# Narrower per-tile row window with padded one-hot width, and many more groups on the dense path

A Trainium2 kernel in raw Bass, reviewed for correctness before it was run.

## The reference

~~~python
import numpy as np
import jax
import jax.numpy as jnp
def _softmax(x, axis=-1):
    return jax.nn.softmax(x, axis=axis)
def _gelu(x):
    return jax.nn.gelu(x, approximate=True)
def _silu(x):
    return jax.nn.silu(x)
def _sigmoid(x):
    return jax.nn.sigmoid(x)
def _layernorm(x, axis=-1, eps=1e-05):
    m = jnp.mean(x, axis=axis, keepdims=True)
    v = jnp.var(x, axis=axis, keepdims=True)
    return (x - m) / jnp.sqrt(v + eps)
def _scatter_add(tgt, idx, src, axis=0):
    return tgt.at[idx].add(src)
def _segment_sum(src, seg, n):
    return jax.ops.segment_sum(src, seg, n)
kernel_name = 'mk_gnn_preln_d2_gnn_r8_8cc54d'
def setup_inputs(seed: int=0):
    np.random.seed(seed)
    _w = jnp.asarray
    def _rec_inputs():
        import jax
        import jax.numpy as jnp
        _gk = jax.random.key(seed)
        x = -0.000202 + 1 * jax.random.normal(jax.random.fold_in(_gk, 1), (12500, 64), jnp.float32)
        _s = jax.random.randint(jax.random.fold_in(_gk, 2), (100000,), 0, 12500, jnp.int32)
        _d = jax.random.randint(jax.random.fold_in(_gk, 3), (100000,), 0, 12500, jnp.int32)
        _loop = jnp.arange(12500, dtype=jnp.int32)
        src = jnp.concatenate([_s, _d, _loop])
        dst = jnp.concatenate([_d, _s, _loop])
        _o = jnp.argsort(dst, stable=True)
        src = src[_o]
        dst = dst[_o]
        edge_attr_64 = -8.16379e-05 + 0.999858 * jax.random.normal(jax.random.fold_in(_gk, 12), (212500, 64), jnp.float32)
        return (x, src, dst, edge_attr_64)
    x, src, dst, edge_attr_64 = _rec_inputs()
    def _L0_gnn_setup():
        import jax, jax.numpy as jnp
        import numpy as np
        N_NODES = 12500
        N_EDGES = 200000
        EMB = 64
        BN_EPS = 1e-05
        key = jax.random.key(seed)
        ks = jax.random.split(key, 8)
        node_feats = jax.random.normal(ks[0], (N_NODES, EMB), dtype=jnp.float32)
        edge_feats = jax.random.normal(ks[1], (N_EDGES, EMB), dtype=jnp.float32)
        src = jax.random.randint(ks[2], (N_EDGES,), 0, N_NODES, dtype=jnp.int32)
        dst = jax.random.randint(ks[3], (N_EDGES,), 0, N_NODES, dtype=jnp.int32)
        lim1 = 1.0 / np.sqrt(EMB)
        lim2 = 1.0 / np.sqrt(2 * EMB)
        W1 = jax.random.uniform(ks[4], (EMB, 2 * EMB), minval=-lim1, maxval=lim1, dtype=jnp.float32)
        b1 = jax.random.uniform(ks[5], (2 * EMB,), minval=-lim1, maxval=lim1, dtype=jnp.float32)
        W2 = jax.random.uniform(ks[6], (2 * EMB, EMB), minval=-lim2, maxval=lim2, dtype=jnp.float32)
        b2 = jax.random.uniform(ks[7], (EMB,), minval=-lim2, maxval=lim2, dtype=jnp.float32)
        bn_gamma = jnp.ones((EMB,), dtype=jnp.float32)
        bn_beta = jnp.zeros((EMB,), dtype=jnp.float32)
        return {'node_feats': node_feats, 'edge_feats': edge_feats, 'src': src, 'dst': dst, 'W1': W1, 'b1': b1, 'W2': W2, 'b2': b2, 'bn_gamma': bn_gamma, 'bn_beta': bn_beta}
    _L0_gnn_all = _L0_gnn_setup()
    _L0_gnn_in = {k: v for k, v in _L0_gnn_all.items() if k in ('W1', 'b1', 'W2', 'b2', 'bn_gamma', 'bn_beta')}
    del _L0_gnn_all
    def _L1_gnn_setup():
        import jax, jax.numpy as jnp
        import numpy as np
        N = 12500
        E = 200000
        IN_C = 64
        HID_C = 64
        OUT_C = 64
        GW = 0.8
        EPS = 1e-05
        def _gcn_conv(x, W, b, src, dst, enorm, n):
            xw = x @ W
            msg = xw[src] * enorm[:, None]
            out = jax.ops.segment_sum(msg, dst, num_segments=n)
            return out + b
        key = jax.random.key(seed)
        ks = jax.random.split(key, 8)
        node_features = jax.random.normal(ks[0], (N, IN_C), dtype=jnp.float32)
        edges = jax.random.randint(ks[1], (2, E), 0, N, dtype=jnp.int64)
        s1 = 1.0 / np.sqrt(IN_C)
        s2 = 1.0 / np.sqrt(HID_C)
        W1 = jax.random.uniform(ks[2], (IN_C, HID_C), jnp.float32, -s1, s1)
        b1 = jnp.zeros((HID_C,), jnp.float32)
        W2 = jax.random.uniform(ks[3], (HID_C, OUT_C), jnp.float32, -s2, s2)
        b2 = jnp.zeros((OUT_C,), jnp.float32)
        ln_w = jnp.ones((1,), jnp.float32)
        ln_b = jnp.zeros((1,), jnp.float32)
        return {'node_features': node_features, 'edges': edges, 'W1': W1, 'b1': b1, 'W2': W2, 'b2': b2, 'ln_w': ln_w, 'ln_b': ln_b}
    _L1_gnn_all = _L1_gnn_setup()
    _L1_gnn_in = {k: v for k, v in _L1_gnn_all.items() if k in ('W1', 'b1', 'W2', 'b2', 'ln_w', 'ln_b')}
    del _L1_gnn_all
    return {'x': x, 'src': src, 'dst': dst, 'edge_attr_64': edge_attr_64, 'L0_gnn_W1': _L0_gnn_in['W1'], 'L0_gnn_b1': _L0_gnn_in['b1'], 'L0_gnn_W2': _L0_gnn_in['W2'], 'L0_gnn_b2': _L0_gnn_in['b2'], 'L0_gnn_bn_gamma': _L0_gnn_in['bn_gamma'], 'L0_gnn_bn_beta': _L0_gnn_in['bn_beta'], 'L1_gnn_W1': _L1_gnn_in['W1'], 'L1_gnn_b1': _L1_gnn_in['b1'], 'L1_gnn_W2': _L1_gnn_in['W2'], 'L1_gnn_b2': _L1_gnn_in['b2'], 'L1_gnn_ln_w': _L1_gnn_in['ln_w'], 'L1_gnn_ln_b': _L1_gnn_in['ln_b']}
def reference(x, src, dst, edge_attr_64, L0_gnn_W1, L0_gnn_b1, L0_gnn_W2, L0_gnn_b2, L0_gnn_bn_gamma, L0_gnn_bn_beta, L1_gnn_W1, L1_gnn_b1, L1_gnn_W2, L1_gnn_b2, L1_gnn_ln_w, L1_gnn_ln_b):
    import jax
    import jax.numpy as jnp
    def _L0_gnn_ref(node_feats, edge_feats, src, dst, W1, b1, W2, b2, bn_gamma, bn_beta):
        import jax, jax.numpy as jnp
        import numpy as np
        N_NODES = 12500
        N_EDGES = 200000
        EMB = 64
        BN_EPS = 1e-05
        n_nodes = node_feats.shape[0]
        msg = node_feats[src] + edge_feats
        agg = jax.ops.segment_sum(msg, dst, num_segments=n_nodes)
        h = jax.nn.relu(agg @ W1 + b1) @ W2 + b2
        mean = jnp.mean(h, axis=0)
        var = jnp.mean(jnp.square(h - mean), axis=0)
        h = (h - mean) * jax.lax.rsqrt(var + BN_EPS) * bn_gamma + bn_beta
        return h
    def _L1_gnn_ref(node_features, edges, W1, b1, W2, b2, ln_w, ln_b):
        import jax, jax.numpy as jnp
        import numpy as np
        N = 12500
        E = 200000
        IN_C = 64
        HID_C = 64
        OUT_C = 64
        GW = 0.8
        EPS = 1e-05
        def _gcn_conv(x, W, b, src, dst, enorm, n):
            xw = x @ W
            msg = xw[src] * enorm[:, None]
            out = jax.ops.segment_sum(msg, dst, num_segments=n)
            return out + b
        n = node_features.shape[0]
        loops = jnp.arange(n, dtype=edges.dtype)
        src = jnp.concatenate([edges[0], loops])
        dst = jnp.concatenate([edges[1], loops])
        deg = jax.ops.segment_sum(jnp.ones_like(dst, dtype=node_features.dtype), dst, num_segments=n)
        dis = jnp.where(deg > 0, jax.lax.rsqrt(deg), 0.0)
        enorm = dis[src] * dis[dst]
        h = jax.nn.relu(_gcn_conv(node_features, W1, b1, src, dst, enorm, n))
        x = GW * h + (1.0 - GW) * h
        x = jax.nn.relu(_gcn_conv(x, W2, b2, src, dst, enorm, n))
        mean = jnp.mean(x)
        var = jnp.mean((x - mean) ** 2)
        x = (x - mean) * jax.lax.rsqrt(var + EPS) * ln_w + ln_b
        return x
    edge_index = jnp.stack([src, dst])
    h = jnp.maximum(_layernorm(x, axis=-1), 0.0)
    x = x + _L0_gnn_ref(h, edge_attr_64, src, dst, L0_gnn_W1, L0_gnn_b1, L0_gnn_W2, L0_gnn_b2, L0_gnn_bn_gamma, L0_gnn_bn_beta)
    h = jnp.maximum(_layernorm(x, axis=-1), 0.0)
    x = x + _L1_gnn_ref(h, edge_index, L1_gnn_W1, L1_gnn_b1, L1_gnn_W2, L1_gnn_b2, L1_gnn_ln_w, L1_gnn_ln_b)
    return x
_drawn_inputs = setup_inputs
def setup_inputs(seed=0):
    import zlib
    import numpy as np
    out = dict(_drawn_inputs(seed))
    spreads = {'L0_gnn_bn_gamma': (1.0, 0.2),
     'L0_gnn_bn_beta': (0.0, 0.1),
     'L1_gnn_b1': (0.0, 0.1),
     'L1_gnn_b2': (0.0, 0.1)}
    factors = {'L0_gnn_b1': 6.486, 'L0_gnn_b2': 8.0}
    for name, (base, spread) in spreads.items():
        noise = np.random.default_rng([zlib.crc32(name.encode()), seed]).standard_normal(out[name].shape)
        drawn = base * np.exp(spread * noise) if base else spread * noise
        out[name] = jnp.asarray(drawn.astype(out[name].dtype))
    for name, factor in factors.items():
        out[name] = (out[name] * factor).astype(out[name].dtype)
    return out
~~~

## The kernel before

This version passed the check below.

Parts that the change does not touch are left out, as marked.

~~~python
from contextlib import ExitStack
import concourse.bass as bass
from concourse import mybir
ALU = mybir.AluOpType
ACT = mybir.ActivationFunctionType
F32 = mybir.dt.float32
I32 = mybir.dt.int32
F16 = mybir.dt.float16
BF16 = mybir.dt.bfloat16
X = mybir.AxisListType.X
ds = bass.ds
P = 128
F = 64
HID = 128
PN = 125
W = 128
NT = 10
VR = 12
NSLOT = 4
NEDGE = 4
NS = 2
NOH = 3
LAG = 11
DENSE = (4, 5, 5)
EPS = 1e-05
MAGIC = 12582912.0
GW = 0.8
class Sem:
    def __init__(self, handle):
        self.h = handle
        self.n = 0
    def inc(self, ins, by=1):
        ins.then_inc(self.h, by)
        self.n += by
        return (self.h, self.n)
def kernel_body(nc, x, src, dst, edge, W01, b01, W02, b02, gamma, beta,
                          W11, b11, W12, b12, ln_w, ln_b, out):
    N = x.shape[0]
    E = src.shape[0]
    J = N // PN
    G = E // (P * NT)
    R = (E - G * P * NT) // 2
    assert N == J * PN and 1 < R <= P and E == G * P * NT + 2 * R
    NG = G + 1
    JF = J * F
    dense = [min(d, G) for d in DENSE]
    DM = max(dense)
    DG = min(dense)
    DT = DM * NT
    VJ = VR * J
    KC = 4 * J
    assert KC <= 512 and VR == 12 and NT * VR <= P and VJ <= 2048
    pe, act, dve, pool, sp = nc.tensor, nc.scalar, nc.vector, nc.gpsimd, nc.sync
    def wait(eng, *points):
        for h, n in points:
            eng.wait_ge(h, n)
    with ExitStack() as ctx:
        def sb(name, shape, dt=F32):
            return ctx.enter_context(nc.sbuf_tensor(name, shape, dt))
        def sem(name):
            return Sem(ctx.enter_context(nc.semaphore(name)))
        def dram(name, shape):
            return nc.dram_tensor(name, shape, F32, kind="Internal").ap()
        tables = [dram(f"table{k}", [N, F]) for k in range(3)]
        deg_dram = dram("deg_dram", [1, N])
        x1_dram = dram("x1_dram", [N, F])
        o_A = [3 * J * F // 2, 3 * J * F // 2 + P * J // 2]
        o_oh = o_A[1] + P * J // 2
        o_ob = o_oh + NOH * VJ // 2
        o_g = o_ob + NT * PN
        o_e = o_g + NSLOT * NT * F
        o_S = o_e + NEDGE * NT * (F + 1)
        o_v = o_S + NS * NT * W
        AR = o_v + 2 * (F + W)
        acc = sb("acc", [P, N + W])
        arena = sb("arena", [P, AR])
        X1 = arena[:, 0:JF]
        H = arena[:, o_A[0]:o_A[0] + JF]
        C = arena[:, o_A[1]:o_A[1] + JF]
        mean = arena[:, o_v:o_v + J]
        var = arena[:, o_v + J:o_v + 2 * J]
        pst = arena[:, o_e:o_e + (J + 7) // 8 * F].rearrange("p (c f) -> p c f", f=F)
        assert JF == P * J // 2 and 2 * J <= AR - o_v
        srcT = sb("srcT", [P, NT, G - DG], I32)
        relT = sb("relT", [P, NT, G])
        keyT = sb("keyT", [P, DT])
        hibT = sb("hibT", [P, DT])
        rowT = sb("rowT", [P, DM])
        iota16 = sb("iota16", [P, VJ], F16)
        mt = sb("mt", [P, 4])
        src_l = sb("src_l", [P, 2], I32)
        dst_l = sb("dst_l", [P, 2], I32)
        dstb_l = sb("dstb_l", [P, 1], I32)
        rel_l = sb("rel_l", [P, 5])
        base = sb("base", [1, NG], I32)
        iota_i = sb("iota_i", [P, W], I32)
        iota = sb("iota", [P, W])
        rowid = sb("rowid", [P, 1], I32)
        rowf = sb("rowf", [P, 1])
        ident = sb("ident", [P, P])
        ones = sb("ones", [P, P])
        w01 = sb("w01", [F, HID])
        w02 = sb("w02", [HID, F])
        w11 = sb("w11", [F + 1, F])
        w12 = sb("w12", [F + 1, F])
        w12a = sb("w12a", [F, F])
        w12b = sb("w12b", [F + 1, F])
        b01c = sb("b01c", [HID, 1])
        rows = sb("rows", [P, 3, F])
        lnwb = sb("lnwb", [P, 2])
        dis = sb("dis", [P, J])
        dis2 = sb("dis2", [P, J])
        st = sb("st", [P, 4, F])
        sc = sb("sc", [P, 8])
        epst = sb("epst", [P, 1])
        mm = sb("mm", [P, 16])
        flag = sb("flag", [1, 1], I32)
        g_src = sb("g_src", [P, NT], I32)
        g_dst = sb("g_dst", [P, NT], I32)
        g_cur = sb("g_cur", [P, NT])
        psum = ctx.enter_context(nc.psum_tensor("psum", [P, 8, 512], F32))
        ps_b = [psum[:, 3 * i:3 * i + 3, :] for i in range(2)]
        ps_v = psum[:, 6, 0:3 * F]
        ps_g = psum[:, 7, 0:W]
        ps_t = [psum[:, i, :] for i in range(2)]
        ps_h = [psum[:, 3 + i, :] for i in range(2)]
        ps_s = psum[:, 6, :]
        Xs = arena[:, 0:o_A[0]].bitcast(BF16).rearrange("p (j s f) -> p j s f", s=3, f=F)
        A = [arena[:, o:o + P * J // 2].bitcast(BF16) for o in o_A]
        def part(o, k, n):
            return arena[:, o + k * n:o + (k + 1) * n]
        def oh(k):
            return part(o_oh, k, VJ // 2).bitcast(F16)
        def ob(k):
            return part(o_ob, k, NT * PN // 2).bitcast(F16).rearrange("p (t b) -> p t b", b=PN)
        def gbuf(k):
            return part(o_g, k, NT * F).rearrange("p (t f) -> p t f", f=F)
        def ebuf(k):
            return part(o_e, k, NT * (F + 1)).rearrange("p (t f) -> p t f", f=F + 1)
        def sbuf(k):
            return part(o_S, k, NT * W).rearrange("p (t w) -> p t w", w=W)
        def vbuf(k):
            return part(o_v, k, F + W)
        s_c = sem("s_c")
        s_in = [sem(f"s_in{i}") for i in range(6)]
        s_v = sem("s_v")
        s_a = sem("s_a")
        s_p = sem("s_p")
        s_k = sem("s_k")
        s_tab = sem("s_tab")
        s_deg = sem("s_deg")
        s_out = sem("s_out")
        s_gat = [sem(f"s_gat{i}") for i in range(NSLOT)]
        s_edg = [sem(f"s_edg{i}") for i in range(NEDGE)]
        s_oh = sem("s_oh")
        s_bld = sem("s_bld")
        s_ev = sem("s_ev")
        s_app = sem("s_app")
        s_fld = sem("s_fld")
        s_pre = sem("s_pre")
        s_sq = sem("s_sq")
        s_x1 = sem("s_x1")
        s_S = sem("s_S")
        s_mm = sem("s_mm")
        s_add = sem("s_add")
        s_pass = sem("s_pass")
        t_src = sem("t_src")
        t_dst = sem("t_dst")
        t_edg = sem("t_edg")
        t_gat = sem("t_gat")
        t_gd = sem("t_gd")
        t_cur = sem("t_cur")
        t_S = sem("t_S")
        t_mm = sem("t_mm")
        t_add = sem("t_add")
        t_end = sem("t_end")
        def V(ins):
            p = s_v.inc(ins)
            wait(dve, p)
            return p
        edge_g = edge[0:G * P * NT, :].rearrange("(g p t) f -> g p t f", p=P, t=NT)
        edge_r = edge[G * P * NT:E, :].rearrange("(p t) f -> p t f", t=2)
        src_g = src[0:G * P * NT].rearrange("(g p t) -> g p t", p=P, t=NT)
        dst_g = dst[0:G * P * NT].rearrange("(g p t) -> g p t", p=P, t=NT)
        src_r = src[G * P * NT:E].rearrange("(p t) -> p t", t=2)
        dst_r = dst[G * P * NT:E].rearrange("(p t) -> p t", t=2)
        blocks = [(b, min(P, G - b)) for b in range(0, G, P)]
        NB = len(blocks)
        EG = P * NT
        def raw(k, b, r):
            return acc[0:r, (k * NB + b) * EG:(k * NB + b + 1) * EG]
        tblocks = [(b, min(P, DT - b)) for b in range(0, DT, P)]
        TB = len(tblocks)
        o_raw = 2 * NB * EG
        def raw_t(k, b, r):
            o = o_raw + (k * TB + b) * P
            return acc[0:r, o:o + P]
        assert o_raw + 2 * TB * P <= N + W and o_oh + 2 * NB * EG + 5 * TB * P + P <= o_v
        xv = x.rearrange("(p j) f -> p (j f)", p=PN)
        for k, a in ((0, dst), (1, src)):
            for b, (g0, r) in enumerate(blocks):
                rows_d = a[g0 * EG:(g0 + r) * EG].rearrange("(g e) -> g e", e=EG)
                p_raw = s_in[k].inc(sp.dma_start(raw(k, b, r).bitcast(I32), rows_d), 16)
            for b, (t0, r) in enumerate(tblocks):
                rows_d = a[t0 * P:(t0 + r) * P].rearrange("(g e) -> g e", e=P)
                p_raw = s_in[k].inc(sp.dma_start(raw_t(k, b, r).bitcast(I32), rows_d), 16)
            if k == 0:
                p_dst = p_raw
            else:
                p_src = p_raw
        NCH = 4
        JC = J // NCH if J % NCH == 0 else J
        NCH = J // JC
        p_x = []
        for c in range(NCH):
            s = s_in[2] if c == 0 else sem(f"s_xc{c}")
            p_x.append(s.inc(act.dma_start(X1[0:PN, c * JC * F:(c + 1) * JC * F],
                                           xv[:, c * JC * F:(c + 1) * JC * F]), 16))
        s_in[3].inc(sp.dma_start(base[0:1, 0:G], dst[0:G * EG].rearrange("(g e) -> e g", e=EG)[0:1, :],
                                allow_slow_non_contiguous=True), 16)
        s_in[3].inc(sp.dma_start(base[0:1, G:NG], dst[G * EG:G * EG + 1].rearrange("(a b) -> a b", a=1)), 16)
        s_in[3].inc(sp.dma_start(src_l[0:R, :], src_r), 16)
        s_in[3].inc(sp.dma_start(dst_l[0:R, :], dst_r), 16)
        p_small = s_in[3].inc(sp.dma_start(
            dstb_l[0:R, :], dst[G * EG:G * EG + 1].rearrange("(a b) -> a b", a=1).broadcast_to([R, 1])), 16)
        for t, a in ((w01[:, :], W01), (w02[:, :], W02), (w11[0:F, :], W11), (w12[0:F, :], W12),
                     (w11[F:F + 1, :], b11.rearrange("(a b) -> a b", a=1)),
                     (w12b[F:F + 1, :], b12.rearrange("(a b) -> a b", a=1))):
            s_in[4].inc(sp.dma_start(t, a), 16)
        s_in[4].inc(sp.dma_start(b01c[:, :], b01.rearrange("(a b) -> a b", b=1)), 16)
        for i, a in enumerate((b02, gamma, beta)):
            s_in[4].inc(sp.dma_start(rows[:, i, :], a.rearrange("(a b) -> a b", a=1).broadcast_to([P, F])), 16)
        for i, a in enumerate((ln_w, ln_b)):
            p_w = s_in[4].inc(sp.dma_start(lnwb[:, i:i + 1], a.rearrange("(a b) -> a b", a=1).broadcast_to([P, 1])), 16)
        p_i0 = s_k.inc(pool.iota(iota_i[:, :], pattern=[[1, W]], base=0, channel_multiplier=0))
        p_i1 = s_k.inc(pool.iota(rowid[:, :], pattern=[[0, 1]], base=0, channel_multiplier=1))
        iota_w = C[:, 0:VJ].bitcast(I32)
        p_i1 = s_k.inc(pool.iota(iota_w[:, :], pattern=[[1, VJ]], base=0, channel_multiplier=0))
        wait(dve, p_i1)
        p_i16 = V(dve.tensor_copy(iota16[:, :], iota_w))
        V(dve.tensor_copy(iota[:, :], iota_i[:, :]))
        V(dve.tensor_copy(rowf[:, :], rowid[:, :]))
        p_id = V(dve.tensor_scalar(ident[:, :], iota[:, 0:P], rowf[:, 0:1], None, ALU.is_equal))
        V(dve.memset(epst[:, :], EPS))
        V(dve.memset(mm[:, :], 0.0))
        p_ones = V(dve.memset(ones[:, :], 1.0))
        relf = [part(o_oh, b, EG)[0:r] for b, (g0, r) in enumerate(blocks)]
        srcf = [part(o_oh, NB + b, EG)[0:r] for b, (g0, r) in enumerate(blocks)]
        o_t = o_oh + 2 * NB * EG
        def tile_f(k):
            return part(o_t, k, TB * P)
        rowf_g = part(o_t + 5 * TB * P, 0, P)
        wait(dve, p_dst)
        for b, (g0, r) in enumerate(blocks):
            V(dve.tensor_copy(relf[b], raw(0, b, r).bitcast(I32)))
            V(dve.tensor_copy(mm[0:r, 15:16], relf[b][:, 0:1]))
            V(dve.tensor_scalar(relf[b], relf[b], mm[0:r, 15:16], None, ALU.subtract))
            V(dve.tensor_reduce(mm[0:r, 4 * b:4 * b + 1], relf[b], X, ALU.max))
            V(dve.tensor_reduce(mm[0:r, 4 * b + 1:4 * b + 2], relf[b], X, ALU.min))
        wait(dve, p_src)
        for b, (g0, r) in enumerate(blocks):
            p_raw2 = V(dve.tensor_copy(srcf[b], raw(1, b, r).bitcast(I32)))
        tdst, tsrc, tkey, tb, tq_ = (tile_f(i) for i in range(5))
        V(dve.memset(mt[:, :], 0.0))
        for b, (t0, r) in enumerate(tblocks):
            c0, c1 = b * P, (b + 1) * P
            V(dve.tensor_copy(tdst[0:r, c0:c1], raw_t(0, b, r).bitcast(I32)))
            V(dve.tensor_copy(tsrc[0:r, c0:c1], raw_t(1, b, r).bitcast(I32)))
            V(dve.tensor_copy(mt[0:r, 0:1], tdst[0:r, c0:c0 + 1]))
            V(dve.tensor_scalar(tdst[0:r, c0:c1], tdst[0:r, c0:c1], mt[0:r, 0:1], None, ALU.subtract))
            V(dve.tensor_reduce(mt[0:r, 1:2], tdst[0:r, c0:c1], X, ALU.max))
            V(dve.tensor_reduce(mt[0:r, 2:3], tdst[0:r, c0:c1], X, ALU.min))
            V(dve.tensor_scalar(mt[0:r, 1:2], mt[0:r, 1:2], float(W - VR), None, ALU.add))
            V(dve.tensor_tensor(mm[0:r, 4:5], mm[0:r, 4:5], mt[0:r, 1:2], ALU.max))
            V(dve.tensor_tensor(mm[0:r, 5:6], mm[0:r, 5:6], mt[0:r, 2:3], ALU.min))
            a, q = tsrc[0:r, c0:c1], tq_[0:r, c0:c1]
            V(dve.tensor_scalar(q, a, 1.0 / J, 0.5 / J - 0.5, ALU.mult, ALU.add))
            V(dve.tensor_scalar(q, q, MAGIC, None, ALU.add))
            V(dve.tensor_scalar(tb[0:r, c0:c1], q, MAGIC, None, ALU.subtract))
            V(dve.scalar_tensor_tensor(out=q, in0=tb[0:r, c0:c1], scalar=-float(J), in1=a,
                                       op0=ALU.mult, op1=ALU.add))
            p_tile = V(dve.scalar_tensor_tensor(out=tkey[0:r, c0:c1], in0=tdst[0:r, c0:c1], scalar=float(J),
                                                in1=q, op0=ALU.mult, op1=ALU.add))
        V(dve.memset(rowf_g, 0.0))
        NRB = [(g0, min(r, DM - g0)) for g0, r in blocks if g0 < DM]
        assert len(NRB) == 1
        rD = NRB[0][1]
        p_rows = V(dve.tensor_tensor(
            rowf_g[0:rD, 0:NT * VR].rearrange("p (t r) -> p t r", r=VR),
            relf[0][0:rD, 0:EG:P].rearrange("p (t a) -> p t a", a=1).broadcast_to([rD, NT, VR]),
            iota[0:rD, 0:VR].rearrange("p (a r) -> p a r", a=1).broadcast_to([rD, NT, VR]), ALU.add))
        wait(dve, p_small)
        V(dve.tensor_copy(rel_l[0:R, 0:2], dst_l[0:R, :]))
        V(dve.tensor_copy(rel_l[0:R, 4:5], dstb_l[0:R, :]))
        V(dve.tensor_scalar(rel_l[0:R, 2:4], rel_l[0:R, 0:2], rel_l[0:R, 4:5], None, ALU.subtract))
        V(dve.tensor_copy(mm[0:R, 12:14], rel_l[0:R, 2:4]))
        V(dve.tensor_reduce(mm[:, 14:15], mm[:, 0:14], X, ALU.max))
        V(dve.tensor_reduce(mm[:, 15:16], mm[:, 0:14], X, ALU.min))
        V(dve.tensor_scalar(mm[:, 0:1], mm[:, 14:15], float(W - 1), None, ALU.is_gt))
        V(dve.tensor_scalar(mm[:, 1:2], mm[:, 15:16], 0.0, None, ALU.is_lt))
        p_f = V(dve.tensor_tensor(mm[:, 2:3], mm[:, 0:1], mm[:, 1:2], ALU.add))
        tq = []
        k = 0
        free = {}
        nt_b = 512 // G if G < 512 else 1
        nt_b = min(nt_b, NT)
        for what, mats in (("src", srcf), ("rel", relf)):
            for t0 in range(0, NT, nt_b):
                n = min(nt_b, NT - t0)
                pt = ps_t[k % 2]
                wait(pe, p_raw2, p_id, *([free[k - 2]] if k >= 2 else []))
                for i in range(n):
                    for b, (g0, r) in enumerate(blocks):
                        last = pe.transpose(pt[:, i * G + g0:i * G + g0 + r],
                                            mats[b][:, t0 + i:EG:NT], ident[0:r, 0:r])
# ... lines 316 to 351 left out
        p_zero = V(dve.memset(acc[:, :], 0.0))
        engines = [pe, act, dve, pool, sp]
        for eng in engines:
            wait(eng, p_flag)
        fv = nc.values_load(flag[0:1, 0:1], engines=[e.engine for e in engines], min_val=0, max_val=1)
        def bc_f(t, j0, j1):
            return t[0:PN, j0:j1].rearrange("p (j a) -> p j a", a=1).broadcast_to([PN, j1 - j0, F])
        def v3(t, j0, j1):
            return t[0:PN, j0 * F:j1 * F].rearrange("p (j f) -> p j f", f=F)
        def norm_table(k, ready, scale):
            done, part_b = [], []
            for c in range(NCH):
# ... lines 364 to 370 left out
                else:
                    wait(pool, p)
                    p = s_k.inc(pool.tensor_tensor(v3(H, j0, j1), v3(X1, j0, j1), bc_f(mean, j0, j1),
                                                   ALU.subtract))
                wait(act, p)
# ... lines 376 to 383 left out
            for c in range(NCH):
# ... lines 385 to 393 left out
                s_tab.inc(sp.dma_start(tables[k].rearrange("(p j) f -> p (j f)", p=PN)[:, j0 * F:j1 * F],
                                       H[0:PN, j0 * F:j1 * F]), 16)
            return done
        def split_table(ready):
            for c in range(NCH):
# ... lines 399 to 401 left out
                for i in range(3):
# ... lines 403 to 408 left out
                    src_t = C
            return p
        turn = {"S": 0, "g": 0, "w": 0}
        point = {}
        def jobs_of(nt, gb, eb):
            jobs = [(eb, t, F + 1) for t in range(nt)] if eb is not None else []
            if gb is not None:
                jobs[1:1] = [(gb, t, F) for t in range(nt)]
            return jobs
        def run_jobs(ps, jobs, S, parts, row=None):
            n = len(jobs) + (row is not None)
# ... lines 420 to 422 left out
            for i, job in enumerate(order):
# ... lines 424 to 426 left out
                else:
                    buf, t, m = job
                    last = pe.matmul(ps[0:m, :], buf[0:parts, t, 0:m], S[0:parts, t, :], start=a, stop=z)
            return last
        def fast_pass(k):
            rows_a = F + 1 if k == 0 else F
            D = dense[k]
# ... lines 434 to 442 left out
            while wins or gl:
                at = (q + 1) * span / (n_uses + 1)
                q += 1
                if wins and (wins[0][0] <= at or not gl):
                    ready_at, i = wins.pop(0)
                    events.append((max(at, ready_at), 2, "win", i))
# ... lines 449 to 460 left out
            def shape(u):
                return (P, NT) if u[1] < G else (R, 2)
            def make_S(upto):
                while made["S"] < min(upto, len(order_s)):
# ... lines 465 to 469 left out
                    if g < G:
                        rel = relT[:, :, g:g + 1].broadcast_to([P, NT, W])
                        it = iota[:, :].rearrange("p (a w) -> p a w", a=1).broadcast_to([P, NT, W])
                        ins = dve.tensor_tensor(sbuf(n % NS), rel, it, ALU.is_equal)
                    else:
                        rel = rel_l[0:R, 2:4].rearrange("p (t a) -> p t a", a=1).broadcast_to([R, 2, W])
                        it = iota[0:R, :].rearrange("p (a w) -> p a w", a=1).broadcast_to([R, 2, W])
                        ins = dve.tensor_tensor(sbuf(n % NS)[0:R, 0:2, :], rel, it, ALU.is_equal)
                    point["S", n] = s_S.inc(ins)
            def gather(upto):
                while made["g"] < min(upto, len(order_g)):
# ... lines 481 to 484 left out
                    if ("gfree", n - NSLOT) in point:
                        wait(pool, point["gfree", n - NSLOT])
                    for t in range(nt):
                        idx = srcT[:, t, g - DG:g - DG + 1] if g < G else src_l[0:R, t:t + 1]
                        point["gat", n] = s_gat[n % NSLOT].inc(pool.indirect_dma_start(
                            out=gbuf(n % NSLOT)[0:parts, t, :], out_offset=None, in_=tables[k],
                            in_offset=bass.IndirectOffsetOnAxis(ap=idx, axis=0)), 16)
            def load_edges(upto):
                while k == 0 and made["e"] < min(upto, len(uses)):
                    n = made["e"]
                    g = uses[n][1]
                    made["e"] += 1
                    if n >= NEDGE:
                        wait(sp, point["efree", n - NEDGE])
                    if g < G:
                        d = sp.dma_start(ebuf(n % NEDGE)[:, :, 0:F], edge_g[g])
                    else:
                        d = sp.dma_start(ebuf(n % NEDGE)[0:R, 0:2, 0:F], edge_r)
                    point["edg", n] = s_edg[n % NEDGE].inc(d, 16)
            pend = None
            now = want = 0
            def settle(s=None):
                nonlocal pend
                if pend is not None and (s is None or s >= pend[3]):
                    add(*pend[0:2])
                    make_S(pend[2])
                    pend = None
            def add(w, g):
                wait(dve, point["mm", w])
                if ("add", w - 1) in point:
                    wait(dve, point["add", w - 1])
                b = dve.value_load(base[0:1, g:g + 1], min_val=0, max_val=N - 1)
                win = acc[0:rows_a, ds(b, W)]
                point["add", w] = s_add.inc(dve.tensor_tensor(win, win, ps_g[0:rows_a, :], ALU.add))
            def make_ob(i):
                if i < D:
                    if ("bld", k, i * NT - NT - 1) in point:
                        wait(dve, point["bld", k, i * NT - NT - 1])
                    src_v = hibT[:, i * NT:(i + 1) * NT].rearrange("p (t a) -> p t a", a=1)
                    it = iota16[:, 0:PN].rearrange("p (a b) -> p a b", a=1).broadcast_to([P, NT, PN])
                    point["ob", i] = s_oh.inc(dve.tensor_tensor(ob(i % 2), src_v.broadcast_to([P, NT, PN]), it,
                                                                ALU.is_equal))
            def make_oh(s):
                if s < steps:
                    if s >= NOH:
                        wait(dve, point["bld", k, s - NOH])
                    point["oh", s] = s_oh.inc(dve.tensor_scalar(oh(s % NOH), iota16[:, :], keyT[:, s:s + 1], None,
                                                                ALU.is_equal))
            def step(s):
                i, t = s // NT, s % NT
                if t == 4:
                    make_ob(i + 1)
                make_oh(s + NOH - 1)
                if s - LAG - 1 >= 0 and (s - LAG) % NT == 0:
                    fold((s - LAG - 1) // NT)
                settle(s)
                if s < steps:
                    wait(pe, point["oh", s])
                    if t == 0:
                        wait(pe, point["ob", i])
                    if s >= 2:
                        wait(pe, point["ev", s - 2])
                    for c in range(3):
                        last = pe.matmul(ps_b[s % 2][0:PN, c, 0:KC], ob(i % 2)[:, t, :],
                                         oh(s % NOH)[:, c * KC:(c + 1) * KC], start=True, stop=True)
                    point["bld", k, s] = s_bld.inc(last)
                a = s - LAG
                if 0 <= a < steps:
                    ai, at = a // NT, a % NT
                    if at == 0:
                        wait(pe, point["ev", ai * NT + NT - 1])
                        if ai >= 1:
                            wait(pe, point["fold", ai - 1])
                    for j in range(at * J // NT, (at + 1) * J // NT):
                        last = pe.matmul(ps_v, A[ai % 2][0:PN, j:(P - 1) * J + j + 1:J],
                                         Xs[0:PN, j, :, :], start=(j == 0), stop=(j == J - 1))
                    if at == NT - 1:
                        point["app", ai] = s_app.inc(last)
                if s < steps:
                    wait(act, point["bld", k, s])
                    if t == 0 and i >= 2:
                        wait(act, point["app", i - 2])
                    point["ev", s] = s_ev.inc(act.copy(
                        A[i % 2][0:PN, t * VJ:(t + 1) * VJ].rearrange("p (c k) -> p c k", c=3),
                        ps_b[s % 2][0:PN, :, 0:KC]))
            def fold(i):
                if i >= D:
                    return
                wait(dve, point["app", i])
                if i >= 2:
                    wait(dve, point["win", i - 2])
                v = vbuf(i % 2)
                point["fold", i] = s_fld.inc(dve.tensor_reduce(
                    v[:, 0:F], ps_v.rearrange("p (s f) -> p f s", s=3), X, ALU.add))
                point["row", i] = s_fld.inc(dve.tensor_scalar(
                    v[:, F:F + W], iota[:, :], rowT[:, i:i + 1], None, ALU.is_equal))
            def use(u):
                nonlocal pend, want
                kind, g = u
                parts, nt = shape(u)
                n_e, w = seq_e[u], seq_w[u]
                settle()
                if u in seq_s:
                    wait(pe, point["S", seq_s[u]])
                S = sbuf(seq_s[u] % NS) if u in seq_s else None
                gb = row = eb = None
                if k == 0:
                    eb = ebuf(n_e % NEDGE)
                if kind == "win":
                    wait(pe, point["row", g])
                    row = vbuf(g % 2)
                    if k == 0:
                        wait(pe, point["edg", n_e])
                elif k == 0:
                    wait(dve, point["gat", seq_g[u]], point["edg", n_e])
                    p = s_pre.inc(dve.tensor_tensor(eb[0:parts, 0:nt, 0:F], eb[0:parts, 0:nt, 0:F],
                                                    gbuf(seq_g[u] % NSLOT)[0:parts, 0:nt, :], ALU.add))
                    point["gfree", seq_g[u]] = p
                    wait(pe, p)
                else:
                    wait(pe, point["gat", seq_g[u]])
                    gb = gbuf(seq_g[u] % NSLOT)
                if w > 0:
                    wait(pe, point["add", w - 1])
                last = run_jobs(ps_g, jobs_of(nt, gb, eb), S, parts, row)
                p = s_mm.inc(last)
                point["mm", w] = p
                if kind == "win":
                    point["win", g] = p
                elif k > 0:
                    point["gfree", seq_g[u]] = p
                if u in seq_s:
                    point["Sfree", seq_s[u]] = p
                    want = order_s.index(u) + 1 + NS
                if kind == "gat":
                    gather(order_g.index(u) + 1 + NSLOT)
                if k == 0:
                    point["efree", n_e] = p
                    load_edges(n_e + 1 + NEDGE)
                pend = (w, g, want, now + 2)
            gather(NSLOT)
            load_edges(NEDGE)
            make_ob(0)
            for s in range(NOH - 1):
                make_oh(s)
            make_S(NS)
            for _, _, kind, v in events:
                if kind == "step":
                    step(v)
                    now = v
                else:
                    use((kind, v))
            settle()
            wait(dve, point["add", turn["w"] + len(uses) - 1])
            turn["S"] += len(s_uses)
            turn["g"] += len(order_g)
            turn["w"] += len(uses)
        def take(eng, s, n=1):
            eng.wait_ge(s.h, n)
            eng.sem_clear(s.h)
        def slow_group(k, g, parts, nt):
# ... lines 646 to 655 left out
            if k == 0:
                sp.dma_start(ebuf(0)[0:parts, 0:nt, 0:F], e).then_inc(t_edg.h, 16)
            take(pool, t_src, 16)
            for t in range(nt):
                pool.indirect_dma_start(
                    out=gbuf(0)[0:parts, t, :], out_offset=None, in_=tables[k],
                    in_offset=bass.IndirectOffsetOnAxis(ap=g_src[0:parts, t:t + 1], axis=0)).then_inc(t_gat.h, 16)
            pool.wait_ge(t_gat.h, 16 * nt)
            pool.dma_reset(range(t_gat.h.num, t_gat.h.num + 1))
            pool.sem_clear(t_gat.h)
            pool.sem_inc(t_gd.h, 1)
            take(dve, t_dst, 16)
            dve.tensor_copy(g_cur[0:parts, 0:nt], g_dst[0:parts, 0:nt]).then_inc(t_cur.h, 1)
# ... lines 669 to 672 left out
            with nc.Fori(0, (N + W - 1) // W, 1, engines=[pe.engine, dve.engine]) as w:
                cur = g_cur[0:parts, 0:nt].rearrange("p (t a) -> p t a", a=1).broadcast_to([parts, nt, W])
                it = iota[0:parts, :].rearrange("p (a w) -> p a w", a=1).broadcast_to([parts, nt, W])
                dve.tensor_tensor(sbuf(0)[0:parts, 0:nt, :], cur, it, ALU.is_equal).then_inc(t_S.h, 1)
                take(pe, t_S)
# ... lines 678 to 694 left out
        def run_pass(k, acc_ready, ready):
            tab = (s_tab.h, s_tab.n)
            wait(pool, p_srcT, p_small, p_t, tab)
            wait(sp, p_t)
            for q in range(2):
# ... lines 700 to 710 left out
            for q in range(2):
                p = V(dve.memset(A[q][0:PN, NT * VJ:P * J], 0.0))
            wait(pe, p_xs, p)
            wait(act, p)
# ... lines 715 to 719 left out
            wait(dve, p)
            return p
        done = norm_table(0, p_x, None)
        p_acc = run_pass(0, p_zero, done)
# ... lines 724 to 727 left out
        def bc_row(t, n):
            return t.rearrange("p (a f) -> p a f", a=1).broadcast_to([PN, n, F])
        wait(sp, p_acc)
        p_xr = s_x1.inc(sp.dma_start(X1[0:PN, :], xv), 16)
        wait(pool, p_xr, p_w)
        p_xb = s_k.inc(pool.tensor_tensor(v3(X1, 0, J), v3(X1, 0, J), bc_row(rows[0:PN, 2, :], J), ALU.add))
        acc_j = acc[:, 0:N].rearrange("f (p j) -> f j p", j=J)
        wait(pe, p_w, p_acc)
# ... lines 736 to 738 left out
        JH = 4
        assert J % 2 == 0
        chunks = [(j, min(J, j + JH)) for j in range(0, J, JH)]
        hid, up, freed = {}, {}, {}
# ... lines 743 to 753 left out
        for c, (j0, j1) in enumerate(chunks):
# ... lines 755 to 757 left out
            wait(pe, hid[c])
            if c % 2 == 0 and c >= 4:
                wait(pe, freed[c // 2 - 2])
            for j in range(j0, j1):
# ... lines 762 to 772 left out
        NP = c // 2 + 1
        def node_sum(n, *terms):
# ... lines 775 to 778 left out
            wait(dve, p)
            return p
        def partials():
            V(dve.tensor_reduce(st[0:PN, 3, :], pst[0:PN, 0:NP, :].rearrange("p c f -> p f c"), X, ALU.add))
# ... lines 783 to 802 left out
        NP = NCH
# ... lines 804 to 819 left out
        def self_loops(ready):
            freed = {}
            accv = acc[0:F, 0:N].rearrange("f (p j) -> f j p", j=J)
            for c, j0 in enumerate(range(0, J, 4)):
# ... lines 824 to 832 left out
                freed[c] = s_a.inc(act.copy(accv[:, j0:j1, :], ps_h[c % 2][0:F, 0:(j1 - j0) * PN]
                                            .rearrange("f (j p) -> f j p", p=PN)))
            return freed[c]
        V(dve.tensor_scalar(w12a[:, :], w12[0:F, :], GW, None, ALU.mult))
        p_w12 = V(dve.scalar_tensor_tensor(out=w12b[0:F, :], in0=w12[0:F, :], scalar=1.0 - GW, in1=w12a[:, :],
# ... lines 838 to 856 left out
        def to_table(c, j0, j1, ps):
# ... lines 858 to 860 left out
            if c % 4 == 3 or j1 == J:
                a = c // 4 * 32
                wait(sp, p)
                s_tab.inc(sp.dma_start(tables[2].rearrange("(p j) f -> p (j f)", p=PN)[:, a * F:j1 * F],
                                       H[0:PN, a * F:j1 * F]), 16)
            return p
        by_node(w11, to_table)
        p_acc = run_pass(2, self_loops(p_h[-1]), [p_h[min(len(p_h) - 1, ((c + 1) * JC - 1) // 8)] for c in range(NCH)])
        wait(sp, p_acc)
        p_xr = s_x1.inc(sp.dma_start(X1[0:PN, :], x1_dram.rearrange("(p j) f -> p (j f)", p=PN)), 16)
        def to_rows(c, j0, j1, ps):
            p = V(dve.scalar_tensor_tensor(out=v3(C, j0, j1), in0=ps, scalar=0.0, in1=bc_f(dis, j0, j1),
                                           op0=ALU.max, op1=ALU.mult))
            V(dve.tensor_reduce(mm[0:PN, c:c + 1], C[0:PN, j0 * F:j1 * F], X, ALU.add))
            return p
        by_node(w12b, to_rows)
        NC = (J + 7) // 8
        assert NC <= 16
        V(dve.tensor_reduce(sc[0:PN, 0:1], mm[0:PN, 0:NC], X, ALU.add))
        node_sum(1, sc[0:PN, 0:1])
# ... lines 881 to 911 left out
_INS = ['x', 'src', 'dst', 'edge_attr_64', 'L0_gnn_W1', 'L0_gnn_b1', 'L0_gnn_W2', 'L0_gnn_b2',
        'L0_gnn_bn_gamma', 'L0_gnn_bn_beta', 'L1_gnn_W1', 'L1_gnn_b1', 'L1_gnn_W2', 'L1_gnn_b2',
        'L1_gnn_ln_w', 'L1_gnn_ln_b']
def kernel(**inputs):
# ... lines 916 to 921 left out
    for name in _INS:
        a = _np.ascontiguousarray(inputs[name])
        arrays[f"in_{name}_dram"] = a
        args.append(nc.dram_tensor(f"in_{name}_dram", a.shape, _mybir.dt.from_np(a.dtype), kind="ExternalInput").ap())
    out = nc.dram_tensor("out_0_dram", inputs['x'].shape, _mybir.dt.float32, kind="ExternalOutput").ap()
    kernel_body(nc, *args, out)
    r = _run(nc, [arrays], core_ids=[0])
    return r.results[0]["out_0_dram"]
~~~

## The change

The dense path builds, for each 128-edge tile, a count matrix from one-hot matmuls and applies it to the node table on TensorE instead of gathering rows. The change cuts the destination rows kept per tile from 12 to 11, which shrinks the one-hot, the build matmuls and the PSUM evacuation. Since 11·J does not split evenly over three banks, the width is padded to `VP = 3 * KC`, and each tile's spill is replaced by the next tile's columns. With the cheaper tile, the dense path grows from 4, 5 and 5 groups of the three passes to 57, 64 and 64.

~~~diff
--- before.py
+++ after.py
@@ -14,15 +14,15 @@
 HID = 128
 PN = 125
 W = 128
 NT = 10
-VR = 12
+VR = 11
 NSLOT = 4
 NEDGE = 4
 NS = 2
 NOH = 3
 LAG = 11
-DENSE = (4, 5, 5)
+DENSE = (57, 64, 64)
 EPS = 1e-05
 MAGIC = 12582912.0
 GW = 0.8
 class Sem:
@@ -47,10 +47,11 @@
     DM = max(dense)
     DG = min(dense)
     DT = DM * NT
     VJ = VR * J
-    KC = 4 * J
-    assert KC <= 512 and VR == 12 and NT * VR <= P and VJ <= 2048
+    KC = (VJ + 11) // 12 * 4
+    VP = 3 * KC
+    assert KC <= 512 and NT * VR <= P and VP <= 2048 and (NT - 1) * VJ + VP <= P * J
     pe, act, dve, pool, sp = nc.tensor, nc.scalar, nc.vector, nc.gpsimd, nc.sync
     def wait(eng, *points):
         for h, n in points:
             eng.wait_ge(h, n)
@@ -65,9 +66,9 @@
         deg_dram = dram("deg_dram", [1, N])
         x1_dram = dram("x1_dram", [N, F])
         o_A = [3 * J * F // 2, 3 * J * F // 2 + P * J // 2]
         o_oh = o_A[1] + P * J // 2
-        o_ob = o_oh + NOH * VJ // 2
+        o_ob = o_oh + NOH * VP // 2
         o_g = o_ob + NT * PN
         o_e = o_g + NSLOT * NT * F
         o_S = o_e + NEDGE * NT * (F + 1)
         o_v = o_S + NS * NT * W
@@ -85,9 +86,9 @@
         relT = sb("relT", [P, NT, G])
         keyT = sb("keyT", [P, DT])
         hibT = sb("hibT", [P, DT])
         rowT = sb("rowT", [P, DM])
-        iota16 = sb("iota16", [P, VJ], F16)
+        iota16 = sb("iota16", [P, VP], F16)
         mt = sb("mt", [P, 4])
         src_l = sb("src_l", [P, 2], I32)
         dst_l = sb("dst_l", [P, 2], I32)
         dstb_l = sb("dstb_l", [P, 1], I32)
@@ -129,9 +130,9 @@
         A = [arena[:, o:o + P * J // 2].bitcast(BF16) for o in o_A]
         def part(o, k, n):
             return arena[:, o + k * n:o + (k + 1) * n]
         def oh(k):
-            return part(o_oh, k, VJ // 2).bitcast(F16)
+            return part(o_oh, k, VP // 2).bitcast(F16)
         def ob(k):
             return part(o_ob, k, NT * PN // 2).bitcast(F16).rearrange("p (t b) -> p t b", b=PN)
         def gbuf(k):
             return part(o_g, k, NT * F).rearrange("p (t f) -> p t f", f=F)
@@ -233,10 +234,10 @@
         for i, a in enumerate((ln_w, ln_b)):
             p_w = s_in[4].inc(sp.dma_start(lnwb[:, i:i + 1], a.rearrange("(a b) -> a b", a=1).broadcast_to([P, 1])), 16)
         p_i0 = s_k.inc(pool.iota(iota_i[:, :], pattern=[[1, W]], base=0, channel_multiplier=0))
         p_i1 = s_k.inc(pool.iota(rowid[:, :], pattern=[[0, 1]], base=0, channel_multiplier=1))
-        iota_w = C[:, 0:VJ].bitcast(I32)
-        p_i1 = s_k.inc(pool.iota(iota_w[:, :], pattern=[[1, VJ]], base=0, channel_multiplier=0))
+        iota_w = C[:, 0:VP].bitcast(I32)
+        p_i1 = s_k.inc(pool.iota(iota_w[:, :], pattern=[[1, VP]], base=0, channel_multiplier=0))
         wait(dve, p_i1)
         p_i16 = V(dve.tensor_copy(iota16[:, :], iota_w))
         V(dve.tensor_copy(iota[:, :], iota_i[:, :]))
         V(dve.tensor_copy(rowf[:, :], rowid[:, :]))
@@ -564,9 +565,9 @@
                     wait(act, point["bld", k, s])
                     if t == 0 and i >= 2:
                         wait(act, point["app", i - 2])
                     point["ev", s] = s_ev.inc(act.copy(
-                        A[i % 2][0:PN, t * VJ:(t + 1) * VJ].rearrange("p (c k) -> p c k", c=3),
+                        A[i % 2][0:PN, t * VJ:t * VJ + VP].rearrange("p (c k) -> p c k", c=3),
                         ps_b[s % 2][0:PN, :, 0:KC]))
             def fold(i):
                 if i >= D:
                     return
~~~

## The check

The check is the build for the chip, then a run in the instruction-level simulator with its race detector on. The run must end, and the outputs must be finite and agree with the reference within bounds. The ways it can end:

A. it passes
B. a data race: two accesses to the same memory (SBUF, PSUM or DRAM) that nothing orders, a PSUM bank conflict among them
C. a semaphore race: a wait that different increments can meet, or an increment or clear that is not ordered with a wait and can change what the wait sees
D. deadlock or hang: instructions wait on each other for ever, whether the build finds the cycle, the simulator stops, or the run times out
E. NaN or inf turns up in an output or on the way
F. wrong values: finite, but they differ from the reference by more than the check allows
G. a read of memory that was never written or still holds another tile's data, or an access out of bounds
H. the build refuses the kernel: no space, an operand or instruction that the hardware rules do not allow, or a check of the builder such as low-precision accumulation
I. the chip stops the program with an error

## The review, before the run

**Sizes.** J=100, G=166, R=10 and EG=1280. VJ=1100, `KC = (VJ + 11) // 12 * 4` = 368 and VP=1104. The assert holds: 368 ≤ 512, 110 ≤ 128, 1104 ≤ 2048, and 9·1100+1104 = 11004 ≤ 12800. Integers up to 1103 are exact in F16, so `is_equal` against `keyT` is exact.

**SBUF.** The arena is 33410 words, or 133640 B, and `acc` is 50512 B. `keyT` and `hibT` grow to 2560 B each, while `srcT` shrinks to 4360 B. The sum is about 210.6 kB with padding, under the roughly 212.9 kB the Trainium skill's SBUF page leaves usable.

**Setup staging.** DT=640 gives five tile blocks. `raw_t` ends at column 6400 of `acc`. The tile scratch ends at o_oh+8448 = 30848, below o_v = 33026. It now reaches the `ebuf` area and the start of `sbuf`. `wait(sp, p_t)` and `wait(pool, p_srcT, p_small, p_t, tab)` guard the DMA writers. The DVE side, and the transposes that fill 640 columns of `keyT`, are in omitted lines. The visible loops handle blocks generically.

**Window test.** The flag rises if a tile spans more than 11 nodes, through `float(W - VR)`. Mean degree is 17, so a violation needs ten consecutive nodes with at most 126 edges in total. That is about 3e-5 per tile, or about 2% over 640 tiles. It selects the slow path, which is meant to give the same result. Without the flag, keys stay ≤ 1099, so padding columns 1100..1103 receive zeros.

**Evacuation into A, the least trusted place.** `A[i % 2][0:PN, t * VJ:t * VJ + VP]` now writes four columns into tile t+1's range, and copy t+1 rewrites them. Both copies run on ScalarE. Copy s+1 waits for `bld` s+1, and that build waited only for `ev` s-1, so no semaphore orders copy s before copy s+1. The order rests on ScalarE's FIFO. This is write after write on one in-order engine, with no read between. The stale-data hazard that the skill's VectorE page measures is read after write. The final values are right if the engine writes in order. A detector that demands a semaphore for every same-engine overlap would report it here.

**Spill at t=9.** Columns 11000..11003 overlap the DVE memset of `NT*VJ:P*J`. `wait(act, p)` orders the two, and the written values are zeros.

**Readers of A.** PE waits for `point["ev", ai * NT + NT - 1]`. Only ScalarE increments `s_ev`, so that count covers all ten copies. Reuse waits for `app` i-2 at t=0. That `app` is emitted earlier in the same step, since (i-2)·10+9+11 = 10i.

**Rotations over the longer loops:**
- `oh`: `make_oh(s)` waits for `bld` s-3, already emitted.
- `ob`: the refill for i+1 waits for the last build of group i-1.
- `ps_b`: PE waits for `ev` s-2.
- `ps_v`: PE waits for the previous `fold`.
- `vbuf`: `fold(i)` waits for `win` i-2. Uses fall about every 3.5 to 4 steps and folds every 10, so that window precedes it.
- `ps_g`: PE waits for the previous `add`, and `add` waits for `mm`.

Each visible wait names a point already emitted, so no cycle is visible. `ev`, `ob`, `app` and `fold` keys are not keyed by pass, but the visible reads follow a fresh write in the same pass.

**Indices.** `srcT[:, t, g - DG]` runs up to 165-57 = 108, inside 109 columns. `len(NRB) == 1` holds for DM=64. Rows 110..127 of the window matmul multiply zero rows of A, because the memset now starts at 11000. That larger memset (floats 5500..6400) stays within the same last table chunk (4800..6400) as before.

**Numerics.** Counts are small integers in bf16, and the table is split into three bf16 parts. More groups on this path should not change the error class.

Chances: A 0.56, B 0.28, C 0.01, D 0.03, E 0.01, F 0.04, G 0.03, H 0.04, I 0.00.

Forecast: A

## The result

The version failed with a data race.

~~~text
RaceCondition: Single-core race (core 0)
WRITE(arena) without proper synchronization with prior op WRITE(arena) which is Activation instruction #25, but this WRITE is only synchronized with Activation instructions through #24.
Prior Instruction I-939 : ACT TensorCopy wait:S[s_bld]>=1 out=[dt.bfloat16@arena_set+19200:[[66820, 125], [1, 1104]]] in=[dt.float32@psum_set:[[4096, 125], [512, 3], [1, 368]]]  update:S[s_ev]++1
Current Instruction I-947 : ACT TensorCopy wait:S[s_bld]>=2 out=[dt.bfloat16@arena_set+20300:[[66820, 125], [1, 1104]]] in=[dt.float32@psum_set+1536:[[4096, 125], [512, 3], [1, 368]]]  update:S[s_ev]++1
~~~

## The repair

A later version passed the same check. Against the failing version:

~~~diff
--- before.py
+++ after.py
@@ -559,18 +559,20 @@
                     for j in range(at * J // NT, (at + 1) * J // NT):
                         last = pe.matmul(ps_v, A[ai % 2][0:PN, j:(P - 1) * J + j + 1:J],
                                          Xs[0:PN, j, :, :], start=(j == 0), stop=(j == J - 1))
                     if at == NT - 1:
                         point["app", ai] = s_app.inc(last)
                 if s < steps:
                     wait(act, point["bld", k, s])
                     if t == 0 and i >= 2:
                         wait(act, point["app", i - 2])
+                    if t > 0:
+                        wait(act, point["ev", s - 1])
                     point["ev", s] = s_ev.inc(act.copy(
                         A[i % 2][0:PN, t * VJ:t * VJ + VP].rearrange("p (c k) -> p c k", c=3),
                         ps_b[s % 2][0:PN, :, 0:KC]))
             def fold(i):
                 if i >= D:
                     return
                 wait(dve, point["app", i])
                 if i >= 2:
                     wait(dve, point["win", i - 2])
~~~

## Why

**The fault.** The new evacuation writes more columns than the spacing between tiles. Each ScalarE copy goes to `A[i % 2][0:PN, t * VJ:t * VJ + VP]`. With J=100, VJ is 1100, `KC = (VJ + 11) // 12 * 4` is 368 and VP is 1104. Copy t therefore covers four columns at the start of tile t+1's range. In the passing version VR was 12, so VJ was 1200, KC was 400 and three banks of 400 gave exactly 1200. Neighbouring copies were disjoint and needed no order between them.

**The message in numbers.** `arena_set+19200` counts bf16 elements. It equals word 9600, which is `o_A[0]`, so the prior write is tile 0 of `A[0]`. It runs over elements 19200..20303. The current write starts at 20300, which is 19200 + 1100, so it is tile 1. The two share elements 20300..20303 on 125 partitions. The waits `S[s_bld]>=1` and `S[s_bld]>=2` are the first two builds of the first pass, so these are steps s=0 and s=1.

**Why nothing orders them.** Copy s waits only for `point["bld", k, s]`, plus an `app` point at t=0 once i ≥ 2. The build of step s waits for an evacuation only through `if s >= 2:` and `wait(pe, point["ev", s - 2])`. At s=1 that wait does not exist, so no semaphore tells the second copy that the first, Activation #25, has finished. That is the message's "only synchronized with Activation instructions through #24". From s=2 on, the chain reaches copy s-2 and never copy s-1. The gap is thus present at every step with t > 0, and the checker stops at the first.

**The repair.** `if t > 0:` with `wait(act, point["ev", s - 1])` makes ScalarE wait for the completion of its own preceding copy. That copy is earlier in ScalarE's program and its increment depends on nothing later, so the wait closes no cycle. Within one group it covers every overlapping pair, because there only neighbours overlap.

At t=0 no new wait is needed. Copy s-1 then belongs to the other half of `A`, and its spill at t=9 ends at column 11004 of 12800. From i = 2 on, the copies of group i-2 into the same half are covered by `wait(act, point["app", i - 2])`: that apply waited for the last `ev` of group i-2.

The two lines are the whole repair, and with them the same check passes. They cure the race, since the second write now starts after a completion signal of the first. They do not merely hide it.

**What is not involved.** The larger `DENSE` counts play no part in the reported pair, which falls in the first group of the first pass and would exist with four groups too (not run). The resized `iota16` and `oh` buffers are not touched by the two copies in the message.

**What is not settled.** The failing version's outputs were never compared. The order matters for values. Columns 1100..1103 of a tile are zeros while keys stay at or below 1099. If the earlier copy landed last, it would replace tile t+1's counts for its first destination row and j = 0..3 with zeros. Whether that order can occur is not shown.

## On a chip

This is not settled: the Trainium skill's page "PSUM — Partial Sum Buffer" calls ScalarE's queue strict FIFO, but no page measures whether the writes of two back-to-back ScalarE copies can land out of order. If they did, the code shows that real counts would be overwritten with zeros and edges would be lost silently. If they land in issue order, only the checker objects.

## The review in hindsight

The review found the exact place, called it the least trusted, and traced the missing order correctly: "no semaphore orders copy s before copy s+1". It even wrote that a detector demanding a semaphore for every same-engine overlap "would report it here". It then chose A with 0.56, and B got only 0.28.

The step that went wrong is the forecast drawn from "The order rests on ScalarE's FIFO. This is write after write on one in-order engine, with no read between." That argues about final values, while the check includes a race detector. The detector was held more likely than not, without support, to take program order on one engine as synchronization.

The code pointed the other way. The helper `V` increments `s_v` and makes DVE wait on its own instruction, and `add` makes DVE wait for `point["add", w - 1]` before touching a window that may overlap the last one. The earlier version's neighbouring evacuation copies had no such wait, but they were disjoint at 3·400 = 1200 = VJ, so its pass said nothing about overlapping ones.

## What to carry to other kernels

When a change pads a write beyond its stride, compare width with spacing: any excess makes neighbouring writes overlap that were disjoint before, and orderings nobody needed become required. In this check, two overlapping writes from one engine were a race until a semaphore wait on the first one's completion stood between them. For such a pair, follow the waits back and find the last own instruction they prove complete; a double-buffer wait on step s-2 says nothing about step s-1.
